# A change to a kernel

A Trainium2 kernel in raw Bass. Each change is traced through the code before it is run; then its result is given, and at the end why.

## The inputs

From the reference program:

~~~python
kernel_name = 'mk_gps_d2_gnn_r8_1495c2'
~~~

The reference program's inputs, by name, type and shape:

~~~text
x: float32 [6250, 256]
src: int32 [200000]
dst: int32 [200000]
edge_type_8: int32 [200000]
node_type_4: int32 [6250]
L0_gnn_k_linears: float32 [4, 256, 256]
L0_gnn_q_linears: float32 [4, 256, 256]
L0_gnn_v_linears: float32 [4, 256, 256]
L0_gnn_a_linears: float32 [4, 256, 256]
L0_gnn_relation_att: float32 [8, 4, 64, 64]
L0_gnn_relation_msg: float32 [8, 4, 64, 64]
L0_gnn_relation_pri: float32 [8, 4]
L0_gnn_skip: float32 [4]
L0_mix_Wqkv: float32 [1536, 256]
L0_mix_Wout: float32 [256, 512]
L0_mix_bout: float32 [256]
L0_ffn_attention_mask: float32 [8, 1, 1, 512]
L0_ffn_wr: float32 [256, 1]
L0_ffn_br: float32 [1]
L0_ffn_w1: float32 [256, 1024]
L0_ffn_b1: float32 [1024]
L0_ffn_w2: float32 [1024, 256]
L0_ffn_b2: float32 [256]
L1_gnn_W1: float32 [256, 64]
L1_gnn_b1: float32 [64]
L1_gnn_g1: float32 [64]
L1_gnn_be1: float32 [64]
L1_gnn_W2: float32 [64, 2]
L1_gnn_b2: float32 [2]
L1_gnn_g2: float32 [2]
L1_gnn_be2: float32 [2]
L1_gnn_Wd: float32 [2, 256]
L1_gnn_bd: float32 [256]
L1_mix_w_norm1: float32 [256]
L1_mix_w_qkv: float32 [256, 768]
L1_mix_w_out: float32 [256, 256]
L1_mix_b_out: float32 [256]
L1_mix_w_norm2: float32 [256]
L1_ffn_Wr: float32 [256, 8]
L1_ffn_br: float32 [8]
L1_ffn_W1: float32 [8, 256, 256]
L1_ffn_b1: float32 [8, 256]
L1_ffn_g1: float32 [8, 256]
L1_ffn_be1: float32 [8, 256]
L1_ffn_m1: float32 [8, 256]
L1_ffn_v1: float32 [8, 256]
L1_ffn_W2: float32 [8, 256, 256]
L1_ffn_b2: float32 [8, 256]
L1_ffn_g2: float32 [8, 256]
L1_ffn_be2: float32 [8, 256]
L1_ffn_m2: float32 [8, 256]
L1_ffn_v2: float32 [8, 256]
L1_ffn_Wo: float32 [8, 256, 256]
L1_ffn_bo: float32 [8, 256]
~~~

## The kernel

This version passes the check below. Parts that the changes do not touch are left out, as marked.

~~~python
from contextlib import ExitStack
import numpy as np
import concourse.bass as bass
from concourse import mybir
F32 = mybir.dt.float32
I32 = mybir.dt.int32
BF16 = mybir.dt.bfloat16
U32 = mybir.dt.uint32
ALU = mybir.AluOpType
ACT = mybir.ActivationFunctionType
AX = mybir.AxisListType
P = 128
# ... lines 13 to 15 left out
NT = 50
# ... lines 17 to 21 left out
G = 8
# ... lines 23 to 28 left out
CW = C_V + D
NS = 52
FAR = 1 << 20
HOTS = G * P + G * NT
# ... lines 33 to 40 left out
        self.eng, self.sem, self.n, self.base = eng, sem, 0, 0
# ... lines 42 to 63 left out
def wait_count(eng, sem, count):
    if not (isinstance(count, int) and count <= 0):
        eng.wait_ge(sem, count)
# ... lines 67 to 73 left out
def index_tables(nc, sem, bank, c, dram, src, dst, etype, ntype):
    with ExitStack() as ctx:
# ... lines 76 to 127 left out
        ready, gathered, turned, copied, stored = (sem(x) for x in (
# ... lines 129 to 133 left out
        def _(sp):
# ... lines 135 to 165 left out
            sp.wait_ge(copied, RB)
# ... lines 167 to 174 left out
        def _(v):
# ... lines 176 to 184 left out
            ch.done(v.tensor_scalar(node[:], c["iota"][:, 0:NT], fifty[:], None, ALU.add))
# ... lines 186 to 199 left out
            ch.done(v.tensor_scalar(kind_f[:], c["iota"][0:1, 0:NS], first_tile[0:1, 1:2], None, ALU.is_ge))
            ch.link(v.scalar_tensor_tensor(base[:], first_tile[:], float(P), bank[4][:, 0:4], ALU.mult, ALU.add))
            ch.done(v.scalar_tensor_tensor(kind_f[:], c["iota"][0:1, 0:NS], first_tile[0:1, 2:3], kind_f[:], ALU.is_ge, ALU.add))
            ch.link(v.tensor_tensor(rank[:], rank[:], base[:].unsqueeze(2).broadcast_to([P, 4, NT]), ALU.add))
            ch.done(v.scalar_tensor_tensor(kind_f[:], c["iota"][0:1, 0:NS], first_tile[0:1, 3:4], kind_f[:], ALU.is_ge, ALU.add))
# ... lines 205 to 212 left out
            ch.done(v.tensor_tensor(tile_hot, c["iota"][:, 0:NS].unsqueeze(1).broadcast_to([P, NT, NS]),
                                    at_of[:, 1, :].unsqueeze(2).broadcast_to([P, NT, NS]), ALU.is_equal))
            ch.done(v.tensor_tensor(place_hot, c["iota"][:].unsqueeze(1).broadcast_to([P, NT, P]),
# ... lines 216 to 230 left out
            ch.done(v.tensor_scalar(edge_of[:], c["iota"][:, 0:NB - 1].unsqueeze(1).broadcast_to([P, RB, NB - 1]),
# ... lines 232 to 300 left out
            for b in range(RB):
# ... lines 302 to 310 left out
                v.tensor_copy(tile_f[:, 0:1], slot[:]).then_inc(copied, 1)
# ... lines 312 to 328 left out
        def _(t):
# ... lines 330 to 342 left out
            for b in range(RB):
                if b >= 2:
                    t.wait_ge(copied, b - 1)
# ... lines 346 to 348 left out
def constants(nc, sb, sem):
    ident = sb("ident", [P, P])
    iota_i = sb("iota_i", [P, P], I32)
    iota = sb("iota", [P, P])
# ... lines 353 to 359 left out
    with nc.Block() as block:
        @block.gpsimd
        def _(g):
            g.memset(ident[:], 0.0).then_inc(made, 1)
            g.iota(iota_i[:], pattern=[[1, P]], base=0, channel_multiplier=0).then_inc(made, 1)
            g.iota(pcol_i[:], pattern=[[0, 1]], base=0, channel_multiplier=1).then_inc(made, 1)
            g.iota(tile_no_i[:], pattern=[[P, RB]], base=0, channel_multiplier=1).then_inc(made, 1)
# ... lines 367 to 370 left out
        def _(v):
            v.wait_ge(made, 4)
            v.tensor_copy(iota[:], iota_i[:]).then_inc(ready, 1)
# ... lines 374 to 377 left out
    return dict(ident=ident, iota=iota, pcol=pcol, tile_no=tile_no, ones=ones, zero=zero, ready=ready, n=6)
# ... lines 379 to 381 left out
def node_tables(nc, sem, psum, bank, c, dram, x_in, w, wqkv, wout, wmix):
    INNER = MH * DK
    with ExitStack() as ctx:
# ... lines 385 to 612 left out
        def _(a):
# ... lines 614 to 617 left out
            def weights_of(j):
                t_ = a.value_load(kinds[0:1, j:j + 1], min_val=0, max_val=3)
                wait_count(a, kv_made, j - 1)
                a.activation(wsl[:, j % 2], wkv[:, :, bass.ds(t_, 1), :].rearrange("p k t d -> p k (t d)"), ACT.Copy
                             ).then_inc(picked, 1)
            def take_half(j, half):
# ... lines 624 to 629 left out
                a.activation((km, vm)[half][:, j % 2], y, ACT.Copy).then_inc(halves_taken, 1)
# ... lines 631 to 634 left out
            def take_q(j):
# ... lines 636 to 638 left out
                a.activation(q[:, j % 2, :], bank[0][:, D:2 * D], ACT.Copy).then_inc(q_taken, 1)
            def high(j, n):
# ... lines 641 to 644 left out
                a.activation(tab[:, j % 2, :, kind * D + cc * P + DK:kind * D + cc * P + P],
                             bank[3 + n % 2 * 2].rearrange("p (r n) -> p r n", r=R), ACT.Copy).then_inc(high_taken, 1)
# ... lines 647 to 742 left out
PACK = G // 2
BITS = 6
def blocks_of(eng, packed, k):
    word = eng.value_load(packed[0:1, bass.ds(k, 1)], min_val=0, max_val=2 ** (PACK * BITS) - 1)
    return [((word >> (n * BITS)) & (2 ** BITS - 1)).with_bounds(min_val=0, max_val=NB - 1) for n in range(PACK)]
def pack_blocks(v, ch, blocks, packed_f, packed):
    four = blocks[:].rearrange("p (m n) -> p m n", n=PACK)
    ch.link(v.tensor_copy(packed_f[:], four[:, :, PACK - 1]))
    for n in range(PACK - 2, -1, -1):
        ch.link(v.scalar_tensor_tensor(packed_f[:], packed_f[:], float(2 ** BITS), four[:, :, n], ALU.mult, ALU.add))
    ch.link(v.tensor_copy(packed[:], packed_f[:]))
def attention_edges(nc, sem, psum, bank, c, dram):
    CHUNK = 16
    with ExitStack() as ctx:
# ... lines 757 to 773 left out
        step_sums = sbt("step_sums", [P, PACK, CW])
        blocks = step_sums[0:1].rearrange("p m n -> p (m n)")[:, 0:T // 2].bitcast(I32)
        packed_f = step_sums[0:1].rearrange("p m n -> p (m n)")[:, T // 2:T // 2 + T // G]
# ... lines 777 to 793 left out
        def _(sp):
# ... lines 795 to 824 left out
            sp.wait_ge(sum_added, GROUPS * PACK)
# ... lines 826 to 829 left out
        def _(g):
# ... lines 831 to 838 left out
            for i in range(1, ITER):
                for s in range(SLOTS):
                    g.wait_ge(index_ready, i * SLOTS + s + 1)
                    for n in range(G):
                        if n % 2 == 0:
                            g.wait_ge(sum_made, ((i - 1) * SLOTS + s) * PACK + n // 2 + 1)
# ... lines 845 to 847 left out
        def _(v):
            def turn(i, s, scores, rest, adds):
# ... lines 850 to 854 left out
                def add(n):
                    if not adds:
                        return
                    v.wait_ge(sum_copied, ka * PACK + n + 1)
                    if n or not isinstance(ka, int) or ka:
                        v.wait_ge(sum_added, ka * PACK + n)
                    o = acc[:, bass.ds(at[n], 1), :].rearrange("p b n -> p (b n)")
                    v.tensor_tensor(o, o, step_sums[:, n, :], ALU.add).then_inc(sum_added, 1)
# ... lines 863 to 919 left out
        def _(a):
            def copy(i, s):
                k = i * SLOTS + s
                if not isinstance(k, int) or k:
                    a.wait_ge(sum_added, k * PACK)
                    a.wait_ge(carry_stored, k * 16)
                for n in range(PACK):
                    a.wait_ge(sum_made, k * PACK + n + 1)
                    a.activation(step_sums[:, n, :], bank[4 + n % 2][:, 0:CW], ACT.Copy).then_inc(sum_copied, 1)
# ... lines 929 to 933 left out
            def store(i, s):
                k = i * SLOTS + s
                a.wait_ge(sum_copied, k * PACK + PACK)
                a.dma_start(dram["carry"][bass.ds(k * G, G)].rearrange("(m x) n -> x m n", x=2), step_sums[BW:P, :, :]
                            ).then_inc(carry_stored, 16)
            def mark(i, s):
                wait_after(a, scored, i, s)
                a.wait_ge(col_ready, i * SLOTS + s + 1)
                a.activation(kv[:, s, :, KC + C_LAST], col[:, s, 1, :], ACT.Copy).then_inc(marked[s], 1)
                a.activation(kv[:, s, :, KC + C_CNT], c["ones"][:, 0:G], ACT.Copy).then_inc(marked[s], 1)
            def places(i, s):
                k = i * SLOTS + s
                a.wait_ge(col_ready, k + 1)
                wait_count(a, sum_made, k * PACK)
                for n in range(G):
                    a.activation(ohs[:, n, :], c["iota"][:], ACT.Square, bias=col[:, s, 0, n:n + 1], scale=-1.0
# ... lines 950 to 955 left out
            def indices(i, s):
# ... lines 957 to 959 left out
                a.activation(index[:, s, :], in_chunk(k, slice(0, 1)).rearrange("p c g -> p (c g)").bitcast(I32), ACT.Copy
                             ).then_inc(index_ready, 1)
            def columns(i, s):
# ... lines 963 to 966 left out
                a.activation(col[:, s], in_chunk(k, slice(1, 3)), ACT.Copy).then_inc(col_ready, 1)
# ... lines 968 to 977 left out
        def _(t):
# ... lines 979 to 1000 left out
            def total(i, s):
# ... lines 1002 to 1006 left out
                for n in range(G):
                    m = n // 2
                    if n % 2 == 0 and (not isinstance(k, int) or k * PACK + m > 1):
                        t.wait_ge(sum_copied, k * PACK + m - 1)
# ... lines 1011 to 1019 left out
def merge_carried(nc, sem, psum, bank, c, dram):
    with ExitStack() as ctx:
# ... lines 1022 to 1032 left out
        final_p, before = sbt("final_p", [P, 1]), sbt("before", [P, RB])
# ... lines 1034 to 1079 left out
        def _(a):
# ... lines 1081 to 1084 left out
            for b in range(RB):
                a.wait_ge(added, b + 1)
                a.activation(tot[:, b, :], bank[5 + b % 2][:, 0:CW], ACT.Copy).then_inc(kept, 1)
# ... lines 1088 to 1172 left out
def after_attention(nc, sem, psum, bank, c, wmix, w, dram, x_out, dinv):
    with ExitStack() as ctx:
# ... lines 1175 to 1178 left out
        S = 8
# ... lines 1180 to 1238 left out
        def _(a):
            a.wait_ge(w_in, 64)
            a.activation(sg[:], skip[:], ACT.Sigmoid).then_inc(sg_ready, 1)
            for j in range(NS):
                a.wait_ge(turned, j + 1)
                wait_count(a, made, j - S + 1)
                a.activation(aggt[:, j % S].rearrange("p c n -> p (c n)"), bank[j % 4][:, 0:D], ACT.Copy).then_inc(aggt_ready, 1)
# ... lines 1246 to 1315 left out
def layernorm_scores(nc, sem, c, x_dram, base_out, w, score, rs, shift):
    S = 3
    with ExitStack() as ctx:
# ... lines 1319 to 1330 left out
        w_in, eps_ready, iota_made, dve = (sem(f"ls_{n}") for n in ("w_in", "eps", "iota", "dve"))
# ... lines 1332 to 1345 left out
        def _(g):
            g.iota(node_i[:], pattern=[[P, NT]], base=0, channel_multiplier=1).then_inc(iota_made, 1)
# ... lines 1348 to 1397 left out
def routed_ffn(nc, sem, psum, bank, c, w, score, rs, shift, x_in, x_out):
# ... lines 1399 to 1402 left out
    with ExitStack() as ctx:
# ... lines 1404 to 1415 left out
        before, tot, upto = sbt("before", [P, NT]), sbt("tot", [P, NT]), sbt("upto", [P, NT])
# ... lines 1417 to 1444 left out
        def _(g):
            g.affine_select(out=tri[:], in_=c["ones"][:], compare_op=ALU.is_gt, fill=0.0, base=0, pattern=[[1, P]],
                            channel_multiplier=-1).then_inc(tri_made, 1)
            g.iota(node_i[:], pattern=[[P, NT]], base=1, channel_multiplier=1).then_inc(iota_made, 1)
# ... lines 1449 to 1517 left out
        def _(a):
            def take(i):
# ... lines 1520 to 1522 left out
                a.activation(xt[:, i % 2, :, 0:cols], bank[6].rearrange("p (c n) -> p c n", c=2)[:, :, 0:cols], ACT.Copy).then_inc(taken, 1)
# ... lines 1524 to 1538 left out
        def _(v):
# ... lines 1540 to 1555 left out
            def search(half):
                for r in range(ROUNDS):
                    q = float(4 ** (ROUNDS - 1 - r))
                    j = half * ROUNDS + r
                    ch.link(v.tensor_scalar(cand[:], c["iota"][:, 1:4], q, low[:], ALU.mult, ALU.add))
# ... lines 1561 to 1601 left out
            for k in range(NT // PIECE):
# ... lines 1603 to 1605 left out
                ch.done(v.tensor_tensor(tile_hot[:, a:b, :], c["iota"][:, 0:FT].unsqueeze(1).broadcast_to([P, PIECE, FT]),
                                        over(at[:, 1, :]), ALU.is_equal))
                ch.done(v.tensor_tensor(place_hot[:, a:b, :], c["iota"][:].unsqueeze(1).broadcast_to([P, PIECE, P]),
# ... lines 1609 to 1664 left out
def layernorm_first_product(nc, sem, bank, c, x_dram, xt, xn_dram, w1, y_dram, y3_dram, dinv, rs1):
    with ExitStack() as ctx:
# ... lines 1667 to 1736 left out
                wait_after(v, sd_ready, i, s)
                v.reciprocal(rs[:, s], sd[:, s]).then_inc(rs_ready[s], 1)
                wait_after(v, rs_ready, i, s)
                wait_after(v, turned, i, s, 2)
                wait_after(v, stored, i, s, 2, per=16)
                wait_after(v, squared, i, s, 2, per=LT)
                for n in range(LT):
                    v.tensor_scalar(xn[:, s, n, :], x[:, s, n, :], mv[:, s, n, 0:1], rs[:, s, n:n + 1],
                                    ALU.subtract, ALU.mult).then_inc(xn_ready[s], 1)
            def take(i, s):
                wait_after(v, turned, i, s)
                first = (i * 2 + s) * LT * P
                for cc in range(2):
                    for n in range(3):
                        w = min(2, LT - 2 * n)
                        v.tensor_copy(xt[:, cc, first + 2 * n * P:first + (2 * n + w) * P].rearrange("p (t n) -> p t n", n=P),
                                      bank[3 * s + n][:, 0:w * D].rearrange("p (t c n) -> p t c n", c=2, n=P)[:, :, cc, :]
                                      ).then_inc(taken[s], 1)
            def take_y(i, s):
                k = i * 2 + s
                wait_after(v, y_made, i, s)
                wait_after(v, y_stored, i, s, 2, per=16)
                wait_after(v, part_less, i, s, 2, per=2)
                v.tensor_tensor(y[:, s], bank[6 + s][:, 0:LT * HID].rearrange("p (t n) -> p t n", n=HID),
                                dinv[:, k * LT:(k + 1) * LT].unsqueeze(2).broadcast_to([P, LT, HID]), ALU.mult
                                ).then_inc(y_ready[s], 1)
            v.memset(eps_rms[:], EPS_RMS).then_inc(eps_ready, 1)
            v.memset(eps[:], EPS_LN).then_inc(eps_ready, 1)
            spelled_out(groups, 2, ((0, normalise), (1, statistics), (-1, take), (-2, take_y)))
            v.wait_ge(rms_ready, 1)
            v.reciprocal(rs1[:], rs1[:]).then_inc(rms_done, 1)
            v.wait_ge(rms_done, 1)
        @block.scalar
        def _(a):
            a.wait_ge(eps_ready, 2)
            def root(i, s):
                wait_after(a, var_ready, i, s, per=LT)
                wait_after(a, rs_ready, i, s, 2)
                a.activation(sd[:, s, :], mv[:, s, :, 1], ACT.Sqrt, bias=eps[:]).then_inc(sd_ready[s], 1)
            def squares(i, s):
                k = i * 2 + s
                for n in range(LT):
                    wait_after(a, xn_ready, i, s, per=LT, less=LT - 1 - n)
                    if k or n >= 2:
                        m = k * LT + n - 2
                        wait_count(a, squared[m // LT % 2], m // LT // 2 * LT + m % LT + 1)
                    a.activation(junk[:, (k * LT + n) % 2, :], xn[:, s, n, :], ACT.Square,
                                 accum_out=ss[:, k * LT + n:k * LT + n + 1]).then_inc(squared[s], 1)
            def take_parts(i, s):
                wait_after(a, y_ready, i, s)
                wait_after(a, y3_stored, i, s, 2, per=16)
                a.activation(y3[:, s, :, 0, :], y[:, s], ACT.Copy).then_inc(part_taken[s], 1)
                for n in range(2):
                    wait_after(a, part_less, i, s, per=2, less=1 - n)
                    a.activation(y3[:, s, :, n + 1, :], less[:, s, n], ACT.Copy).then_inc(part_taken[s], 1)
            spelled_out(groups, 2, ((0, root), (-1, squares), (-3, take_parts)))
            for s in range(2):
                a.wait_ge(squared[s], groups // 2 * LT)
            a.activation(rs1[:], ss[:], ACT.Sqrt, bias=eps_rms[:], scale=1.0 / D).then_inc(rms_ready, 1)
        @block.tensor
        def _(t):
            t.wait_ge(w_in, 16)
            def turn(i, s):
                wait_after(t, taken, i, s, 2, per=6)
                for n in range(LT):
                    wait_after(t, xn_ready, i, s, per=LT, less=LT - 1 - n)
                    for cc in range(2):
                        ins = t.transpose(bank[3 * s + n // 2][:, (n % 2) * D + cc * P:(n % 2) * D + (cc + 1) * P],
                                          xn[:, s, n, cc * P:(cc + 1) * P], c["ident"][:])
                ins.then_inc(turned[s], 1)
            def first_product(i, s):
                wait_after(t, taken, i, s, per=6)
                wait_after(t, y_ready, i, s, 2)
                for n in range(LT):
                    k = (i * 2 + s) * LT + n
                    for cc in range(2):
                        ins = t.matmul(bank[6 + s][:, n * HID:(n + 1) * HID], xt[:, cc, k * P:(k + 1) * P], wf[:, cc, :],
                                       start=cc == 0, stop=cc == 1)
                ins.then_inc(y_made[s], 1)
            spelled_out(groups, 2, ((0, turn), (-1, first_product)))
def gcn_edges_and_mix1(nc, sem, psum, bank, c, dram, table, out, xt, w, xn_in, x_in, r_out, rs1):
    W = HID
    S = 8
    SUMS = 4
    PHASE = GROUPS // 4
    with ExitStack() as ctx:
        def sbt(nm, shape, dt=F32):
            return ctx.enter_context(nc.sbuf_tensor(f"g1_{nm}", shape, dt))
        def sems(*names):
            return (sem(f"g1_{n}") for n in names)
        def slots(nm):
            return [sem(f"g1_{nm}{s}") for s in range(S)]
        def pair(nm):
            return [sem(f"g1_{nm}{s}") for s in range(2)]
        acc = sbt("acc", [P, NB, W])
        row = sbt("row", [P, S, G, 3 * W], BF16)
        ends = sbt("ends", [P, GROUPS, 2, G])
        index = sbt("index", [P, S, G], I32)
        place = sbt("place", [P, S, G])
        keep = sbt("keep", [P, S, HOTS], BF16)
        tile_i, tile = sbt("tile_i", [P, S, G], I32), sbt("tile", [P, S, G])
        step_sums = sbt("step_sums", [P, S, PACK, W])
        blocks = sbt("blocks", [1, T // 2], I32)
        packed_f, packed = sbt("packed_f", [1, T // G]), sbt("packed", [1, T // G], I32)
        zrow = sbt("zrow", [NP - NB * BW, W])
        idle = sbt("idle", [P, 3, 640])
        wa = sbt("wa", [P, 2, QKV])
        wn = sbt("wn", [P, 2])
        wo = sbt("wo", [P, 2, D])
        vec = sbt("vec", [P, 2, D])
        b_out = sbt("b_out", [1, D])
        node, valid = sbt("node_i", [P, NT], I32), sbt("valid", [P, NT])
        xs = sbt("xs", [P, 2, 2, P])
        z, ez, pz = (sbt(n, [P, 2, 2 * D]) for n in ("z", "ez", "pz"))
        kk, vv = sbt("kk", [P, 2, D]), sbt("vv", [P, 2, D])
        kvd = sbt("kvd", [P, 2, P])
        ksum, kvm = sbt("ksum", [P, D]), sbt("kvm", [P, 2, D])
        x, xn, o = (sbt(n, [P, 4, D]) for n in ("x", "xn", "o"))
        qt = sbt("qt", [P, 2, D])
        t1, h, qz = z[:, :, 0:D], z[:, :, D:2 * D], ez[:, :, D:2 * D]
        junk = vv
        den, ss, sd, eps = sbt("den", [P, 2, MH]), sbt("ss", [P, 2]), sbt("sd", [P, 2]), sbt("eps", [P, 1])
        blocks_in, cleared, added, stored, gate = sems("blocks_in", "cleared", "added", "stored", "gate")
        pack_chain, w_in, chain, iota_made = sems("pack_chain", "w_in", "chain", "iota_made")
        first_ends_in, ends_in, index_ready, place_ready = sems("first_ends_in", "ends_in", "index_ready", "place_ready")
# ... lines 1862 to 1867 stand in the diff
        dens, q_ready, q_turned, qt_ready, mixed, h_ready, ss_ready, sd_ready, roots, biased, partial, scaled, o_ready = sems(
            "dens", "q_ready", "q_turned", "qt_ready", "mixed", "h_ready", "ss_ready", "sd_ready", "roots", "biased",
            "partial", "scaled", "o_ready")
        x_loaded, xn_loaded, o_stored = pair("x_loaded"), pair("xn_loaded"), pair("o_stored")
        block = ctx.enter_context(nc.Block())
        def groups_of(i, s):
            return [(i, 2 * s), (i, 2 * s + 1)]
        def of_tiles(part):
            def turn(i, s):
                if not isinstance(i, int) or i * 4 + s < NT:
                    part(i * 2 + s // 2, s % 2)
            return turn
        def of_pairs(part):
            def turn(i, s):
                if not isinstance(i, int) or i * 4 + s < NT:
                    part(i, s)
            return turn
        def two_tiles(a, i, s):
            return a[bass.ds((i * 4 + s) * P, 2 * P), :].rearrange("(t p) d -> p t d", p=P)
        def run(eng, edges, first, second, between=None, in_pairs=()):
            def placed(parts, first):
                return tuple((ahead, (lambda i, s, part=part: part(i + first, s)) if part in edges else
                              of_pairs(part) if part in in_pairs else of_tiles(part))
                             for ahead, part in parts)
            each_turn(PHASE, 4, placed(first, 0))
            if between is not None:
                between()
            each_turn(PHASE, 4, placed(second, PHASE // 4))
        @block.sync
        def _(sp):
            sp.dma_start(blocks[:], dram["blocks"].rearrange("(m x) -> m x", x=2)[:, 0:1].rearrange("m x -> x m"),
                         allow_slow_non_contiguous=True).then_inc(blocks_in, 16)
            for a, b, landed in ((0, S, first_ends_in), (S, GROUPS, ends_in)):
                sp.dma_start(ends[:, a:b].rearrange("p k c g -> p (k c g)"),
                             dram["ends"][:, a:b].rearrange("p k c g -> p (k c g)")).then_inc(landed, 16)
            sp.dma_start(wa[:], w["w_qkv"].rearrange("(c p) n -> p c n", p=P)).then_inc(w_in, 16)
            sp.dma_start(wn[:], w["w_norm1"].rearrange("(c p) -> p c", p=P), allow_slow_non_contiguous=True).then_inc(w_in, 16)
            sp.dma_start(wo[:], w["w_out"].rearrange("(c p) n -> p c n", p=P)).then_inc(w_in, 16)
            sp.dma_start(b_out[:], w["b_out"].unsqueeze(0)).then_inc(w_in, 16)
            for n, a in enumerate((w["w_norm2"], w["bd"])):
                sp.dma_start(vec[:, n, :], a.unsqueeze(0).broadcast_to([P, D])).then_inc(w_in, 16)
            for i in range(GROUPS // S):
                for m in range(S):
                    sp.wait_ge(hot_made[m], i + 1)
                    sp.wait_ge(tile_hot[m], i + 1)
                    sp.dma_start(dram["hots"][bass.ds(i * S + m, 1)].rearrange("k p n -> (k p) n"), keep[:, m, :]
                                 ).then_inc(hots_stored[m], 16)
            for m in range(S):
                sp.wait_ge(hots_stored[m], GROUPS // S * 16)
            sp.wait_ge(added, GROUPS * PACK)
            sp.wait_ge(cleared, 2)
            for a, b in ((0, 112), (112, BW)):
                sp.dma_start(out[0:NB * BW].rearrange("(b p) n -> p b n", p=BW)[a:b], acc[a:b]).then_inc(stored, 16)
            sp.dma_start(out[NB * BW:NP], zrow[:]).then_inc(stored, 16)
            sp.wait_ge(stored, 48)
        @block.gpsimd
        def _(g):
            def pause(j):
                wait_count(g, paused, j - 2)
                g.memset(idle[:, j % 3, :], 0.0).then_inc(paused, 1)
            def gather(i, m):
                g.wait_ge(index_ready, i * S + m + 1)
                wait_count(g, made[m], i)
                wait_alone(g, gate)
                for n in range(G):
                    g.indirect_dma_start(out=row[:, m, n, :], out_offset=None, in_=table,
                                         in_offset=bass.IndirectOffsetOnAxis(
                                             ap=index[:, m, n:n + 1].bitcast(U32), axis=0)).then_inc(gathered[m], 16)
                    if n % 4 == 3:
                        pause((i * S + m) * 2 + n // 4)
            g.iota(node[:], pattern=[[P, NT]], base=0, channel_multiplier=1).then_inc(iota_made, 1)
            for i in range(GROUPS // S):
                for m in range(S):
                    gather(i, m)
        @block.tensor
        def _(t):
            def sums(i, s):
                for ii, m in groups_of(i, s):
                    t.wait_ge(hot_made[m], ii + 1)
                    t.wait_ge(gathered[m], ii * 16 * G + 16 * G)
                    if m >= SUMS:
                        t.wait_ge(copied[m - SUMS], ii + 1)
                    else:
                        wait_count(t, copied[m + SUMS], ii)
                    for n in range(G):
                        for x in range(3):
                            ins = t.matmul(bank[m % SUMS][:, n // 2 * W:(n // 2 + 1) * W], keep[:, m, n * P:(n + 1) * P],
                                           row[:, m, n, x * W:(x + 1) * W],
                                           start=n % 2 == 0 and x == 0, stop=n % 2 == 1 and x == 2)
                    ins.then_inc(made[m], 1)
            def product(i, s):
                k = i * 2 + s
                wait_count(t, xs_ready, k + 1)
                wait_count(t, z_ready, k - 1)
                wait_count(t, v_ready, k)
                for cc in range(2):
                    t.matmul(bank[4 + 3 * s], xs[:, s, cc, :], wa[:, cc, 0:2 * D], start=cc == 0, stop=cc == 1)
                for cc in range(2):
                    ins = t.matmul(bank[5][:, 0:D], xs[:, s, cc, :], wa[:, cc, 2 * D:3 * D],
                                   start=cc == 0, stop=cc == 1)
                ins.then_inc(projected, 1)
            def add(i, s):
                k = i * 2 + s
                wait_count(t, k_ready, k + 1)
                wait_count(t, v_ready, k + 1)
                for cc in range(2):
                    t.matmul(bank[6][:, cc * P:(cc + 1) * P], vv[:, s, cc * P:(cc + 1) * P],
                             kk[:, s, cc * P:(cc + 1) * P], start=False, stop=False, skip_group_check=True)
                t.matmul(bank[6][:, D:2 * D], c["ones"][:], kk[:, s, :], start=False, stop=False,
                         skip_group_check=True).then_inc(summed, 1)
            def join():
                t.wait_ge(kvd_ready, 1)
                for cc in range(2):
                    ins = t.matmul(bank[5][:, cc * D:(cc + 1) * D], kvd[:, cc, :], wo[:, cc, :], start=True, stop=True)
                ins.then_inc(joined, 1)
                t.wait_ge(kvm_ready, 1)
            def turn(i, s):
                k = i * 2 + s
                wait_count(t, q_ready, k + 1)
                wait_count(t, h_ready, k - 1)
                t.transpose(bank[4 + 3 * s][:, 0:P], qz[:, s, 0:P], c["ident"][:])
                t.transpose(bank[4 + 3 * s][:, P:D], qz[:, s, P:D], c["ident"][:]).then_inc(q_turned, 1)
            def mix(i, s):
                k = i * 2 + s
                wait_count(t, qt_ready, k + 1)
                for cc in range(2):
                    t.matmul(bank[4 + 3 * s][:, D:2 * D], qt[:, s, cc * P:(cc + 1) * P], kvm[:, cc, :],
                             start=cc == 0, stop=False)
                t.matmul(bank[4 + 3 * s][:, D:2 * D], c["ones"][0:1, :], b_out[:], start=False, stop=True
                         ).then_inc(mixed, 1)
            t.wait_ge(w_ready, 3)
            t.matmul(bank[6], c["zero"][:, 0:P], c["zero"][:], start=True, stop=False, skip_group_check=True)
            run(t, (sums,), ((0, sums), (-2, add), (1, product)), ((0, sums), (0, mix), (1, turn)), join)
        @block.scalar
        def _(a):
            def columns_of(k, m):
                a.activation(index[:, m, :], ends[:, bass.ds(k, 1), 0, :].rearrange("p k g -> p (k g)").bitcast(I32), ACT.Copy
# ... lines 2005 to 2010 stand in the diff
            a.wait_ge(ends_in, 16)
            def copy(i, s):
                for ii, m in groups_of(i, s):
                    if not isinstance(ii, int) or ii + 1 < GROUPS // S:
                        a.wait_ge(gathered[m], ii * 16 * G + 16 * G)
                        a.wait_ge(hot_made[m], ii + 1)
                        columns_of((ii + 1) * S + m, m)
                    a.wait_ge(made[m], ii + 1)
                    wait_count(a, added, ((ii - 1) * S + m + 1) * PACK)
                    a.activation(step_sums[:, m].rearrange("p g n -> p (g n)"), bank[m % SUMS][:, 0:PACK * W], ACT.Copy
                                 ).then_inc(copied[m], 1)
            def columns(i, s):
                k = i * 2 + s
                wait_count(a, projected, k - 1)
                a.activation(xs[:, s], xt[:, :, bass.ds(k * P, P)], ACT.Copy).then_inc(xs_ready, 1)
            def exponential(i, s):
                k = i * 2 + s
                wait_count(a, z_ready, k + 1)
                wait_count(a, k_ready, k - 1)
                a.activation(ez[:, s], z[:, s], ACT.Exp).then_inc(exped, 1)
            def load_rows(i, s):
                if s % 2 == 0:
                    wait_count(a, h_ready, i * 4 + s - 2)
                    a.dma_start(xn[:, s:s + 2, :], two_tiles(xn_in, i, s)).then_inc(xn_loaded[s // 2], 16)
            def load_residual(i, s):
                if s % 2 == 0:
                    wait_count(a, o_ready, i * 4 + s - 2)
                    a.dma_start(x[:, s:s + 2, :], two_tiles(x_in, i, s)).then_inc(x_loaded[s // 2], 16)
            def store(i, s):
                if s % 2 == 1:
                    wait_count(a, o_ready, i * 4 + s + 1)
                    a.dma_start(two_tiles(r_out, i, s - 1), o[:, s - 1:s + 1, :]).then_inc(o_stored[s // 2], 16)
            def take(i, s):
                k = i * 2 + s
                wait_count(a, q_turned, k + 1)
                wait_count(a, mixed, k - 1)
                a.activation(qt[:, s], bank[4 + 3 * s][:, 0:D], ACT.Copy).then_inc(qt_ready, 1)
            def squares(i, s):
                k = i * 2 + s
                wait_count(a, h_ready, k + 1)
                wait_count(a, sd_ready, k)
                wait_count(a, o_ready, k - 1)
                a.activation(junk[:, s], h[:, s], ACT.Square, accum_out=ss[:, s:s + 1]).then_inc(ss_ready, 1)
                wait_count(a, ss_ready, k + 1)
                a.activation(sd[:, s:s + 1], ss[:, s:s + 1], ACT.Sqrt, bias=eps[:], scale=1.0 / D).then_inc(sd_ready, 1)
            run(a, (copy,), ((0, copy), (2, columns), (0, exponential)),
                ((-1, squares), (-2, store), (0, load_residual), (1, load_rows), (0, copy), (1, take)),
                in_pairs=(load_rows, load_residual, store))
            for s in range(2):
                a.wait_ge(o_stored[s], (NI + 1 - s) // 2 * 16)
        @block.vector
        def _(v):
            ch = Chain(v, chain)
            v.memset(acc[:], 0.0).then_inc(cleared, 1)
            v.memset(zrow[:], 0.0).then_inc(cleared, 1)
            v.wait_ge(blocks_in, 16)
            pack_blocks(v, Chain(v, pack_chain), blocks, packed_f, packed)
            ch.done(v.memset(eps[:], EPS_RMS))
            v.wait_ge(w_in, 16 * 6)
            for cc in range(2):
                v.tensor_scalar(wa[:, cc, :], wa[:, cc, :], wn[:, cc:cc + 1], None, ALU.mult).then_inc(w_ready, 1)
            v.wait_ge(iota_made, 1)
            ch.link(v.tensor_copy(valid[:], node[:]))
# ... lines 2074 to 2079 stand in the diff
                    v.wait_ge(index_ready, k + 1)
                    v.tensor_scalar(tile_i[:, m, :], index[:, m, :], 7, None, ALU.logical_shift_right).then_inc(tiled, 1)
                    v.wait_ge(place_ready, k + 1)
# ... lines 2083 to 2095 stand in the diff
                    k = ii * S + m
                    at = blocks_of(v, packed, k)
                    v.wait_ge(copied[m], ii + 1)
                    for n in range(PACK):
                        wait_count(v, added, k * PACK + n)
                        o_ = acc[:, bass.ds(at[n], 1), :].rearrange("p b n -> p (b n)")
                        v.tensor_tensor(o_, o_, step_sums[:, m, n, :], ALU.add).then_inc(added, 1)
            def scale(i, s):
                k = i * 2 + s
                wait_count(v, projected, k + 1)
                wait_count(v, both, 2 * k - 2)
                wait_count(v, summed, k - 1)
                r = rs1[:, bass.ds(k, 1)]
                v.tensor_scalar(z[:, s], bank[4 + 3 * s], r, None, ALU.mult).then_inc(z_ready, 1)
                v.tensor_scalar(vv[:, s], bank[5][:, 0:D], r, None, ALU.mult).then_inc(v_ready, 1)
            def keys(i, s):
                k = i * 2 + s
                v.tensor_scalar(pz[:, s], z[:, s], 0.0, None, ALU.max).then_inc(pos, 1)
                wait_count(v, pos, k + 1)
                wait_count(v, exped, k + 1)
                v.scalar_tensor_tensor(kk[:, s], ez[:, s, D:2 * D], 1.0, pz[:, s, D:2 * D], ALU.min, ALU.add
                                       ).then_inc(both, 1)
                v.scalar_tensor_tensor(xt[:, :, bass.ds(k * P, P)], ez[:, s, 0:D].rearrange("p (c n) -> p c n", c=2), 1.0,
                                       pz[:, s, 0:D].rearrange("p (c n) -> p c n", c=2), ALU.min, ALU.add).then_inc(both, 1)
                wait_count(v, both, 2 * k + 2)
                v.tensor_scalar(kk[:, s], kk[:, s], valid[:, bass.ds(k, 1)], None, ALU.mult).then_inc(k_ready, 1)
            def join():
                v.wait_ge(summed, NT)
                ch.done(v.tensor_copy(ksum[:], bank[6][:, D:2 * D]))
                ch.link(v.memset(kvd[:], 0.0))
                for b in range(4):
                    a_, b_ = b * HD1, (b + 1) * HD1
                    ch.done(v.tensor_copy(kvd[a_:b_, :, a_:b_],
                                          bank[6][:, 0:D].rearrange("p (c n) -> p c n", c=2)[a_:b_, :, a_:b_]))
                ch.settle()
                v.tensor_copy(junk[:, 1, 0:1], eps[:]).then_inc(kvd_ready, 1)
                v.wait_ge(joined, 1)
                v.tensor_copy(kvm[:].rearrange("p c n -> p (c n)"), bank[5]).then_inc(kvm_ready, 1)
            def denominators(i, s):
                k = i * 2 + s
                qk = xt[:, :, bass.ds(k * P, P)]
                v.tensor_tensor(t1[:, s].rearrange("p (c n) -> p c n", c=2), qk, ksum[:].rearrange("p (c n) -> p c n", c=2), ALU.mult
                                ).then_inc(dens, 1)
                wait_count(v, dens, k * 4 + 1)
                v.tensor_reduce(den[:, s, :], t1[:, s].rearrange("p (h d) -> p h d", h=MH), AX.X, ALU.add).then_inc(dens, 1)
                wait_count(v, dens, k * 4 + 2)
                v.tensor_scalar(den[:, s, :], den[:, s, :], EPS_RMS, None, ALU.add).then_inc(dens, 1)
                wait_count(v, dens, k * 4 + 3)
                v.reciprocal(den[:, s, :], den[:, s, :]).then_inc(dens, 1)
                wait_count(v, dens, k * 4 + 4)
                wait_count(v, q_turned, k - 1)
                v.tensor_tensor(qz[:, s].rearrange("p (c h d) -> p c h d", c=2, h=MH // 2), qk.rearrange("p c (h d) -> p c h d", h=MH // 2),
                                den[:, s, :].rearrange("p (c h) -> p c h", c=2).unsqueeze(3).broadcast_to([P, 2, MH // 2, HD1]), ALU.mult
                                ).then_inc(q_ready, 1)
            def residual(i, s):
                k, b = i * 4 + s, s % 2
                wait_count(v, mixed, k + 1)
                v.wait_ge(xn_loaded[s // 2], i * 16 + 16)
                v.tensor_tensor(h[:, b], xn[:, s], bank[4 + 3 * b][:, D:2 * D], ALU.add).then_inc(h_ready, 1)
            def finish(i, s):
                k, b = i * 4 + s, s % 2
                v.wait_ge(x_loaded[s // 2], i * 16 + 16)
                wait_count(v, o_stored[s // 2], i * 16)
                v.tensor_tensor(o[:, s], x[:, s], vec[:, 1, :], ALU.add).then_inc(scaled, 1)
                wait_count(v, sd_ready, k + 1)
                v.reciprocal(sd[:, b:b + 1], sd[:, b:b + 1]).then_inc(roots, 1)
                wait_count(v, scaled, 3 * k + 1)
                v.tensor_tensor(o[:, s], o[:, s], h[:, b], ALU.add).then_inc(scaled, 1)
                wait_count(v, roots, k + 1)
                v.scalar_tensor_tensor(pz[:, b, 0:D], h[:, b], sd[:, b:b + 1], vec[:, 0, :], ALU.mult, ALU.mult
                                       ).then_inc(scaled, 1)
                wait_count(v, scaled, 3 * k + 3)
                v.tensor_tensor(o[:, s], o[:, s], pz[:, b, 0:D], ALU.add).then_inc(o_ready, 1)
            run(v, (front, back), ((0, scale), (-1, keys), (1, front), (0, back)),
                ((2, denominators), (1, front), (-1, finish), (0, back), (0, residual)), join,
                in_pairs=(finish, residual))
def gcn_norm(nc, sem, psum, bank, c, name, W, sums_in, own, dinv, w, relu, w_next, out):
    with ExitStack() as ctx:
        def sbt(nm, shape, dt=F32):
            return ctx.enter_context(nc.sbuf_tensor(f"{name}_{nm}", shape, dt))
# ... lines 2176 to 2198 left out
        def _(g):
            g.iota(node[:], pattern=[[P, NT]], base=0, channel_multiplier=1).then_inc(iota_made, 1)
# ... lines 2201 to 2248 left out
def layernorm_with_graph(nc, sem, name, bank, c, r_dram, zn, w_graph, xt, x_out, w, ew):
    with ExitStack() as ctx:
# ... lines 2251 to 2357 left out
        def _(a):
# ... lines 2359 to 2370 left out
            def take(i, s):
                wait_after(a, turned, i, s)
                first = (i * 2 + s) * LT * P
                for cc in range(2):
                    for n in range(3):
                        w = min(2, LT - 2 * n)
                        a.activation(xt[:, cc, first + 2 * n * P:first + (2 * n + w) * P].rearrange("p (t n) -> p t n", n=P),
                                     bank[3 * s + n][:, 0:w * D].rearrange("p (t c n) -> p t c n", c=2, n=P)[:, :, cc, :],
                                     ACT.Copy).then_inc(taken[s], 1)
# ... lines 2380 to 2414 left out
def gcn_edges_narrow(nc, sem, psum, bank, c, dram, zt, sums):
    W = 2
    S = 4
# ... lines 2418 to 2424 left out
    with ExitStack() as ctx:
# ... lines 2426 to 2466 left out
        def _(sp):
# ... lines 2468 to 2475 left out
            def keep(m):
# ... lines 2477 to 2493 left out
            for k in range(GROUPS):
# ... lines 2495 to 2497 left out
                if k % PER == PER - 1 and k >= 2 * PER:
                    keep(k // PER - 2)
                if k % CHUNK == CHUNK - 1 and k >= 2 * CHUNK:
                    bring_back(k // CHUNK - 2)
            keep(EVICTIONS - 2)
            keep(EVICTIONS - 1)
# ... lines 2504 to 2513 left out
        def _(a):
            def evict(m):
# ... lines 2516 to 2518 left out
                a.activation(out[:, m % 2, :], bank[4 + m % 2], ACT.Copy).then_inc(evicted, 1)
# ... lines 2520 to 2549 left out
        def _(v):
# ... lines 2551 to 2583 left out
            for k in range(GROUPS):
# ... lines 2585 to 2588 left out
                if k == 8:
                    v.wait_ge(blocks_in, 16)
                    ch.link(v.tensor_copy(blk[:], blk_i[:]))
                    ch.link(v.tensor_tensor(block_hot[:], c["iota"][:, 0:NB].unsqueeze(1).broadcast_to([P, RB, NB]),
# ... lines 2593 to 2773 left out
    def sem(name):
        taken.append(nc.alloc_semaphore(name=name))
        return taken[-1]
# ... lines 2777 to 2804 left out
        psum = ctx.enter_context(nc.psum_tensor("psum", [P, 8, 512], F32))
        bank = [psum[:, b, :] for b in range(8)]
# ... lines 2807 to 2831 left out
        ew.update(bo=sb("experts_bo", [P, NE, D]), affine=sb("experts_affine", [P, 2, 2, 2 * NE]), br=sb("experts_br", [P, NE]))
# ... lines 2833 to 2849 left out
~~~

## The check

Each version is built for the chip and then run in the instruction-level simulator with its race detector on. The run must end, and the outputs must be finite and agree with the reference within bounds. A version can fail by a data race, a semaphore race, a deadlock, NaN or inf, wrong values, a read of memory that it has not written, or a refusal by the build. The simulator fills memory that was never written with NaN and refuses most reads of bytes that still belong to an earlier tile.

## Change 1, to the kernel above

~~~diff
--- before.py
+++ after.py
@@ -1862,6 +1862,8 @@
         gathered, hot_made, made, copied = (slots(n) for n in ("gathered", "hot_made", "made", "copied"))
         tile_hot, hots_stored = (slots(n) for n in ("tile_hot", "hots_stored"))
         tiled, paused = sem("g1_tiled"), sem("g1_paused")
+        numbers_ready = sem("g1_numbers_ready")
+        numbers = bank[SUMS - 1][:, PACK * W:PACK * W + P]
         w_ready, xs_ready, projected, z_ready, v_ready, exped, pos, both, k_ready, summed = sems(
             "w_ready", "xs_ready", "projected", "z_ready", "v_ready", "exped", "pos", "both", "k_ready", "summed")
         kvd_ready, joined, kvm_ready = sems("kvd_ready", "joined", "kvm_ready")
@@ -2005,6 +2007,7 @@
                              ).then_inc(index_ready, 1)
                 a.activation(place[:, m, :], ends[:, bass.ds(k, 1), 1, :].rearrange("p k g -> p (k g)"), ACT.Copy
                              ).then_inc(place_ready, 1)
+            a.activation(numbers, c["iota"][:], ACT.Copy).then_inc(numbers_ready, 1)
             a.wait_ge(first_ends_in, 16)
             for m in range(S):
                 columns_of(m, m)
@@ -2074,6 +2077,7 @@
             ch.link(v.tensor_scalar(valid[:], valid[:], float(N), None, ALU.is_lt))
             v.wait_ge(cleared, 2)
             v.tensor_copy(junk[:, 0, 0:1], eps[:]).then_inc(w_ready, 1)
+            v.wait_ge(numbers_ready, 1)
             def front(i, s):
                 for ii, m in groups_of(i, s):
                     k = ii * S + m
@@ -2083,13 +2087,13 @@
                     wait_count(v, made[m], ii)
                     wait_count(v, hots_stored[m], ii * 16)
                     v.tensor_tensor(keep[:, m, 0:G * P].rearrange("p (g n) -> p g n", n=P),
-                                    c["iota"][:].unsqueeze(1).broadcast_to([P, G, P]),
+                                    numbers.unsqueeze(1).broadcast_to([P, G, P]),
                                     place[:, m, :].unsqueeze(2).broadcast_to([P, G, P]), ALU.is_equal).then_inc(hot_made[m], 1)
                     v.wait_ge(tiled, 2 * k + 1)
                     v.tensor_copy(tile[:, m, :], tile_i[:, m, :]).then_inc(tiled, 1)
                     v.wait_ge(tiled, 2 * k + 2)
                     v.tensor_tensor(keep[:, m, G * P:HOTS].rearrange("p (g t) -> p g t", t=NT),
-                                    c["iota"][:, 0:NT].unsqueeze(1).broadcast_to([P, G, NT]),
+                                    numbers[:, 0:NT].unsqueeze(1).broadcast_to([P, G, NT]),
                                     tile[:, m, :].unsqueeze(2).broadcast_to([P, G, NT]), ALU.is_equal).then_inc(tile_hot[m], 1)
             def back(i, s):
                 for ii, m in groups_of(i, s):
~~~

### Trace

1. Hunks in order.
 - Names: adds semaphore `numbers_ready` and view `numbers = bank[SUMS - 1][:, PACK * W:PACK * W + P]`, which is bank 3, 128 fp32 columns from 4*W.
 - ACT, before `a.wait_ge(first_ends_in, 16)`: one activation copies `c["iota"]` into `numbers` and increments `numbers_ready`.
 - DVE, before `front`: `v.wait_ge(numbers_ready, 1)`.
 - DVE, in `front`: both one-hot compares (`keep[:, m, 0:G * P]` and `keep[:, m, G * P:HOTS]`) take in0 from `numbers` instead of SBUF iota.

2. Does the view fit in the bank? The line defining HID is left out. `bank[6 + s][:, 0:LT * HID]` with three two-tile pieces per LT and NT = 50 points to LT = 5, so HID is at most 102. With 64, `numbers` is columns 256 to 383; with 96 it is 384 to 511. A bank holds 512, and both fit.

3. Are the operands legal? ACT writes fp32 into PSUM, a 4-byte dtype. Each compare has one PSUM tensor input; `place` and `tile` are in SBUF, and so is the output. DVE may read PSUM with a stride-0 broadcast as a later dim. No GpSimd instruction names `numbers`. Nothing is refused here.

4. Who writes the bytes before the first read? The ACT copy does, and `v.wait_ge(numbers_ready, 1)` precedes every `front`. One increment and one threshold: no semaphore ambiguity. The ACT copy depends on nothing new, so there is no cycle.

5. Can a matmul destroy the constants? `sums` writes `bank[m % SUMS][:, n // 2 * W:(n // 2 + 1) * W]`, with n//2 up to 3, so columns 0 to 4W-1. `start=` at n even clears has_written bits over the bank, not data, as the Trainium skill's PSUM page states. The other matmuls of this function use banks 4, 5, 6 and 7. The values stay 0..127, and the compares would be numerically right.

6. Is the initial ACT write to bank 3 ordered against PE? The first m = 3 matmul waits `hot_made[3] >= 1`. That comes from DVE after `numbers_ready`, so it is ordered.

7. Are the DVE reads of bank 3 ordered against PE writes to bank 3? Take group ii = 0, m = 3. DVE issues the place compare, which increments `hot_made[3]` to 1, then the tile copy, then the tile compare, which reads `numbers[:, 0:NT]` and increments `tile_hot[3]`.
 PE for m = 3 waits `hot_made[3] >= 1`, `gathered[3] >= 128` and `copied[7] >= 0`, which is vacuous. It does not wait on `tile_hot[3]`; only the sync engine does. So the matmuls into bank 3 and the tile compare reading bank 3 have no edge between them.

8. Does a later front have a guard? DVE order is front(m 0,1), front(2,3), back(0,1), front(4,5), back(2,3), and so on. Front for m = 4 waits `index_ready >= 5`, `place_ready >= 5`, `made[4] >= 0` and `hots_stored[4] >= 0`. The preceding back waits `copied[0]` and `copied[1]` only. Nothing names `made[3]`, so PE's 24 matmuls of m = 3 into bank 3 can run during the m = 4 and 5 compares, each reading 8*128 elements per partition from bank 3.
 Middle trip, ii = 5: front m = 0 waits `made[0] >= 5`, while PE may be at ii = 4, m = 7, again bank 3. Back for m = 6,7 of ii = 4 comes after front of m = 0,1 of ii = 5, so nothing closes it. On the last trips, front for m = 4,5 of the final ii likewise has no wait on `made[3]` of that ii.

9. Do disjoint columns save it? The PSUM page says any two engines on one bank x 32-partition quadrant collide, even at disjoint columns. Both accesses span all 128 partitions. The ACT `copy` for m = 3 and 7 reads bank 3 too, and read against read also collides; its waits are on `made[m]` and `added`, with nothing about the compares in flight.

10. Is bank sharing elsewhere similarly loose? `mix` waits `qt_ready` before writing D:2D of the bank whose 0:D ACT read, and `turn` waits `h_ready`. Those lines keep engines apart by bank, not by column, so the new reads break the discipline.

11. Weighing: values, space, first write and semaphores hold. The fault met first is the unordered bank 3 access, DVE compares against PE matmuls (then ACT copies), recurring in every round of eight groups. The forecast is a PSUM bank conflict reported as a data race. The remaining doubt is how finely the detector treats disjoint columns of one bank.

Verdict before the run: it fails with a data race (chance of passing: 11 in 100).

### Result

The version failed with a data race.

~~~text
PsumBankConflict: PSUM bank conflict (core 0): PE WRITE(psum) and the earlier DVE READ(psum) both use PSUM bank 3, partitions 0-31, and nothing orders them: the earlier instruction is DVE instruction #4386 and engine PE is only synchronized with DVE instructions through #4362.
Prior Instruction I-83320 : DVE TensorTensor wait:S[g1_tiled]>=12 out=[dt.bfloat16@g1_keep_set+8144:[[11392, 128], [1, 400]]] in=[dt.float32@psum_set+1792:[[4096, 128], [0, 8], [1, 50]], dt.float32@g1_tile_set+40:[[64, 128], [1, 8], [0, 50]]] op=AluOpType.is_equal  update:S[g1_tile_hot5]++1
Current Instruction I-74326 :  PE Matmult wait:S[g1_gathered3]>=128 out=[dt.float32@psum_set+1536:[[4096, 128], [1, 64]]] in=[dt.bfloat16@g1_row_set+4608:[[12288, 128], [1, 64]], dt.bfloat16@g1_keep_set+4272:[[11392, 128], [1, 128]]] start_tensor_calc=True stop_tensor_calc=False tile_size=(128, 128) tile_position=(0, 0) 
~~~

## Trying a fix

Step 8 found it: the DVE tile compare with `g1_tiled>=12` and `g1_tile_hot5` (k = 5) reads offset 1792, bank 3, while the PE matmul waiting `g1_gathered3>=128` writes 1536, the same bank. `numbers` needs a bank of its own; all eight are used, so the sums must give one up.

~~~diff
--- before.py
+++ after.py
@@ -1818,5 +1818,5 @@
     W = HID
     S = 8
-    SUMS = 4
+    SUMS = 2
     PHASE = GROUPS // 4
     with ExitStack() as ctx:
@@ -1864,5 +1864,5 @@
         tiled, paused = sem("g1_tiled"), sem("g1_paused")
         numbers_ready = sem("g1_numbers_ready")
-        numbers = bank[SUMS - 1][:, PACK * W:PACK * W + P]
+        numbers = bank[SUMS][:, 0:P]
         w_ready, xs_ready, projected, z_ready, v_ready, exped, pos, both, k_ready, summed = sems(
             "w_ready", "xs_ready", "projected", "z_ready", "v_ready", "exped", "pos", "both", "k_ready", "summed")
@@ -1951,5 +1951,5 @@
                         t.wait_ge(copied[m - SUMS], ii + 1)
                     else:
-                        wait_count(t, copied[m + SUMS], ii)
+                        wait_count(t, copied[m + S - SUMS], ii)
                     for n in range(G):
                         for x in range(3):
~~~

Sums now rotate over banks 0 and 1, and `numbers` alone occupies bank 2, so the compares share a bank with nobody after the initial copy. Bank reuse waits on the group two earlier, wrapping to `copied[6]` and `copied[7]`. The risk is a deadlock from the shorter rotation, but ACT's copy for the preceding turn needs only PE work already issued. The helper `each_turn` is unprinted, which leaves some doubt. Chance of passing: 90 in 100.

The patched version passed the check.

The run confirms that no bank conflict, deadlock or wrong value remains in the simulator; the patched version was not run on a chip. It cures the fault and keeps both compares on PSUM. It gives up sums in four banks: PE now waits for the copy two groups back, not four. "`numbers` needs a bank of its own" is too strong, since waits could order the shared bank. The patch frees two banks and leaves bank 3 idle. "Needs only PE work already issued" is false: ACT's `copy` also waits on `added` for the same slot's group a round earlier and, before the last round, on `gathered[m]` and `hot_made[m]`. None of these waits needs the PE turn that waits for that copy.

## Why change 1 failed

The deciding rule is the one that the Trainium skill's PSUM page gives: two engines on one bank and quadrant at once collide, even at disjoint columns. The check applies it to unordered pairs. Before the change the compares read SBUF `c["iota"]`, so only PE and ACT touched banks 0 to 3, kept apart by `made` and `copied`. On a chip, overlapping accesses of the two engines to one quadrant of the bank raise error 1004, and the read mostly gets wrong data.

The trace in hindsight. The forecast was right, by the real cause. Steps 7 to 9 decided it; step 8 names the m = 4 and 5 compares against the m = 3 matmuls, the reported pair.

Step 8 is false in "each reading 8*128 elements": the tile compares read 8*50 = 400. It is also false in "`copied[0]` and `copied[1]` only": `back` waits on `added` too. Step 9 is false in "its waits are on `made[m]` and `added`, with nothing about the compares": before the last round `copy` also waits on `gathered[m]` and `hot_made[m]`, the latter covering that group's place compare.

Step 2 could only bound HID, because its defining line is left out; the message shows 64. The result settles the doubt about disjoint columns. The ACT-against-DVE conflict and step 7's m = 3 pair were not reported; the patched version has neither, because PE and ACT no longer touch the bank of `numbers` after its first write.

To carry over. When a constant operand moves from SBUF into spare columns of a PSUM bank that other engines still use, check that its write and every read of it are ordered against every other engine's access to that bank and quadrant; free columns are not enough.
